# A change to a kernel

A Trainium2 kernel in raw Bass. Each change is traced through the code before it is run; then its result is given, and at the end why.

## The inputs

From the reference program:

~~~python
kernel_name = 'mk_lm_tower_d2_tok_ids512_r4_9b88ed'
~~~

The reference program's inputs, by name, type and shape:

~~~text
x: int32 [4, 512]
L0_tok_token_emb: float32 [128, 128]
L0_tok_time_lin_w: float32 [64]
L0_tok_time_lin_b: float32 [64]
L0_tok_time_w: float32 [64]
L0_tok_time_b: float32 [64]
L0_tok_vel_w1: float32 [64]
L0_tok_vel_b1: float32 [64]
L0_tok_vel_w2: float32 [128, 64]
L0_tok_vel_b2: float32 [128]
L0_tok_vel_ln_g: float32 [128]
L0_tok_vel_ln_b: float32 [128]
L0_tok_dur_lin_w: float32 [64]
L0_tok_dur_lin_b: float32 [64]
L0_tok_dur_w: float32 [64]
L0_tok_dur_b: float32 [64]
L0_attn_Wq: float32 [1024, 128]
L0_attn_Wk: float32 [1024, 128]
L0_attn_Wv: float32 [1024, 128]
L0_attn_Wu: float32 [128, 1024]
L0_ffn_gfc1_w: float32 [128, 128]
L0_ffn_gfc1_b: float32 [128]
L0_ffn_gfc2_w: float32 [8, 128]
L0_ffn_gfc2_b: float32 [8]
L0_ffn_W1: float32 [512, 128]
L0_ffn_b1: float32 [512]
L0_ffn_W2: float32 [128, 512]
L0_ffn_b2: float32 [128]
L0_ffn_ln_g: float32 [128]
L0_ffn_ln_b: float32 [128]
L0_ffn_tv_W1: float32 [8, 512, 128]
L0_ffn_tv_b1: float32 [8, 512]
L0_ffn_tv_W2: float32 [8, 128, 512]
L0_ffn_tv_b2: float32 [8, 128]
L0_ffn_tv_ln_g: float32 [8, 128]
L0_ffn_tv_ln_b: float32 [8, 128]
L1_attn_w_q: float32 [128, 512]
L1_attn_w_k: float32 [128, 512]
L1_attn_w_v: float32 [128, 512]
L1_attn_w_out: float32 [512, 128]
L1_attn_b_out: float32 [128]
L1_ffn_w1: float32 [64, 128, 256]
L1_ffn_b1: float32 [64, 256]
L1_ffn_w2: float32 [64, 256, 128]
L1_ffn_b2: float32 [64, 128]
L1_ffn_router_w: float32 [128, 64]
L1_ffn_router_b: float32 [64]
~~~

## The kernel

This version passes the check below. Parts that the changes do not touch are left out, as marked.

~~~python
import math
import concourse.bass as bass
from concourse import mybir
from contextlib import ExitStack
F32 = mybir.dt.float32
F32R = mybir.dt.float32r
BF16 = mybir.dt.bfloat16
I32 = mybir.dt.int32
ALU = mybir.AluOpType
ACT = mybir.ActivationFunctionType
AX = mybir.AxisListType
B, S, D = 4, 512, 128
T = B * S
NC = T // 512
H = 8
DH1 = 64
F0 = 512
E0 = 8
E, HF, TOPK = 64, 256, 42
DROP = E - TOPK
PADS = -DROP % 8
VC = 6
LN_EPS = 1e-5
LAG = 3
P0 = 4 * F0 // 2 + 5
C_ID, C_ONES, C_MASK = 0, 128, 256
C_IDX, C_POS, C_POW, C_INC, C_VN, C_TN = 384, 390, 392, 424, 456, 496
C_ALL = 498
R_LW, R_LB, R_W, R_B, R_B2, R_G, R_BETA, R_ALL = 0, 128, 256, 384, 512, 640, 768, 896
K_VW1, K_VB1, K_GB1, K_LNG, K_LNB, K_TVG, K_TVB, K_BOUT, K_ALL = 0, 1, 2, 3, 4, 5, 13, 21, 22
def vocabulary_tower(nc, tok, consts, rows, cols, emb, vel_w2t, a0, gfc1t, gfc2t, gfc2b, ffn, a1, rw, rb, ew, eb2,
                     comb_dram, out):
    ctx = ExitStack()
    with ctx:
        def sb(name, shape, dt):
            return ctx.enter_context(nc.sbuf_tensor(name, shape, dt))
        def sem(name):
            return ctx.enter_context(nc.semaphore(name))
        HT = sb("residual", [128, T], F32)
        XN = sb("normed", [128, T], F32)
        XHI = sb("normed_hi", [128, T], F32R)
        XLO = sb("normed_lo", [128, T], F32R)
        CS = sb("constants", [128, C_ALL], F32)
        RW_ = sb("row_params", [128, R_ALL], F32)
        CP = sb("col_params", [128, K_ALL], F32)
        V2T = sb("vel_w2t", [64, 128], F32)
        IDB = sb("ident_bf16", [128, 128], BF16)
        MKB = sb("mask_bf16", [128, 128], BF16)
        FA = sb("arena_f32", [128, 21568], F32)
        RA = sb("arena_f32r", [128, 17408], F32R)
        SM = sb("small", [128, 256], F32)
        def fa(at, n):
            return FA[:, at:at + n]
        def ra(at, n):
            return RA[:, at:at + n]
        ident = CS[:, C_ID:C_ID + 128]
        mean_w = CS[:, C_ONES:C_ONES + 128]
        mask = CS[:, C_MASK:C_MASK + 128]
        SQ = [fa(512 * i, 512) for i in range(NC)]
        TOKI = fa(2048, 2048).bitcast(I32)
        TOKF = fa(4096, 2048)
        TAB = fa(19501, 768)
        PH = fa(20269, 384)
        KQ = fa(20653, 384)
        VE = fa(21037, 128)
        VH = fa(21165, 40)
        VSQ = fa(21205, 128)
        THI, TLO = ra(0, 768), ra(768, 768)
        OH = [ra(11264 + 2048 * i, 2048) for i in range(2)]
        PB = [fa(2048 + 2048 * i, 2048).rearrange("p (i t) -> p i t", i=4) for i in range(2)]
        WL = fa(6144, 4096).rearrange("p (w c) -> p w c", w=4)
        XTM = ra(0, 4096)
        MN = ra(4096, 4096)
        XTB = ra(8192, 1024)
        QHI = [ra(11264 + 1024 * i, 512) for i in range(2)]
        QLO = [ra(11776 + 1024 * i, 512) for i in range(2)]
        PTHI = [ra(13312 + 1024 * i, 512) for i in range(2)]
        PTLO = [ra(13824 + 1024 * i, 512) for i in range(2)]
        OHI = [ra(15360 + 1024 * i, 512) for i in range(2)]
        OLO = [ra(15872 + 1024 * i, 512) for i in range(2)]
        NMAX = SM[:, 0:8]
        DEN = SM[:, 8:16]
        RDEN = SM[:, 16:24]
        TV = fa(10240, 9 * P0).rearrange("p (e c) -> p e c", e=9)
        WM = [fa(2048 + P0 * i, P0) for i in range(2)]
        H1F = [fa(4106 + 512 * i, 512) for i in range(2)]
        RES = [fa(19501 + 512 * i, 512) for i in range(2)]
        GF1 = fa(20525, 128)
        GF2 = fa(20653, 8)
        GF2B = fa(20661, 8)
        GMB = fa(20669, 128)
        G1HI, G1LO = ra(0, 128), ra(128, 128)
        WSP = [ra(11264 + 2048 * i, 2048) for i in range(2)]
        H1HI = [ra(15360 + 1024 * i, 512) for i in range(2)]
        H1LO = [ra(15872 + 1024 * i, 512) for i in range(2)]
        GS = SM[:, 24:28]
        G = SM[:, 32:64].rearrange("p (b e) -> p b e", b=B)
        LNG, LNB = SM[:, 64:65], SM[:, 65:66]
        WRAW = [fa(6144 + 514 * i, 514) for i in range(2)]
        HG = [fa(2048 + 1024 * i, 1024) for i in range(4)]
        CB = [fa(10240 + 2048 * i, 2048) for i in range(2)]
        CT = FA[0:E, 14336:14336 + T]
        LG = fa(16384, 1024).rearrange("p (c e) -> p c e", c=16)
        PR = fa(17408, 1024).rearrange("p (c e) -> p c e", c=16)
        CW = fa(18432, 1024).rearrange("p (c e) -> p c e", c=16)
        KP = fa(19456, 1024).rearrange("p (c e) -> p c e", c=16)
        LW = fa(20480, 16 * (E + PADS)).rearrange("p (c e) -> p c e", c=16)
        RWT = fa(9220, E)
        RBT = fa(9284, E)
        EB2 = FA[0:E, 9348:9348 + 128]
        HHI = [ra(1024 * i, 1024) for i in range(2)]
        HLO = [ra(2048 + 1024 * i, 1024) for i in range(2)]
        WHI = [ra(4096 + 1024 * i, 512) for i in range(2)]
        WLO = [ra(4608 + 1024 * i, 512) for i in range(2)]
# ... lines 115 to 120 left out
        EPS = SM[:, 144:145]
        ONE = CS[:, C_POW:C_POW + 1]
        TN = CS[:, C_TN:C_TN + 2]
        O1, O2, SEM_, SEMC = SM[:, 148:149], SM[:, 149:150], SM[:, 150:151], SM[:, 151:152]
        VM, VV, VS, VR = SM[:, 152:153], SM[:, 153:154], SM[:, 154:155], SM[:, 155:156]
        RSTD = SM[:, 168:184]
        TVS, T8 = SM[:, 156:158], SM[:, 160:168]
        PS = ctx.enter_context(nc.psum_tensor("banks", [128, 8 * 512], F32))
        def bank(i, n=1):
            return PS[:, 512 * i:512 * (i + n)]
        ld = {k: sem("ld_" + k) for k in ("tok", "const", "rows", "a0", "a1", "ffn", "moe")}
        dve_seq = sem("dve_seq")
        names = """tok_split onehot onehot_used tab_phase tab_sin vel_gelu vel_e vel_sq vel_std emb_tab emb_mm emb_out
            bf_ready eps_ready
            ln_mean ln_xc ln_sq ln_var ln_std ln_rstd ln_bc ln_out ln_src x_hi x_lo
            xt_mm xt_hi xt_lo mn_mm mn_hi mn_lo
            rden p_pool zero_banks xtb_hi xtb_lo q_mm q_hi q_lo s_mm nmax exp p_done pt_mm pt_hi pt_lo av o_hi o_lo y_mm y_add
            gate_w gate_mm gate_sum gate_bc gate_g gate_done mod w_hi w_lo h1_mm h1_act h1_lo y0_mm res0 lnp
            ffn_out logit_mm router dist inv_sum pair comb comb_t comb_s comb_bc comb_b comb_out
            wsplit h_mm gelu scaled hh hl down final out_done""".split()
        s = {k: sem(k) for k in names}
        wld = [sem(f"ld_expert{i}") for i in range(2)]
        cbd = [sem(f"ld_comb{i}") for i in range(2)]
        block = ctx.enter_context(nc.Block())
        def three(pe, o, w_hi, w_lo, x_hi, x_lo, start, stop, **kw):
            pe.matmul(o, w_hi, x_hi, start=start, stop=False, **kw)
            pe.matmul(o, w_hi, x_lo, start=False, stop=False, **kw)
            return pe.matmul(o, w_lo, x_hi, start=False, stop=stop, **kw)
        def bchunk(t, c):
            return t[:, 512 * c:512 * (c + 1)]
        ORDER = [[3, 2, 1, 0], [0, 1, 2, 3]]
        SBANK = [0, 1, 2, 5]
        def seen(layer, c):
            return 128 * (c + 1) if layer == 0 else 512
        def first_query(layer, j):
            return 128 * j if layer == 0 else 0
        @block.sync
        def _(sp):
            sp.dma_start(TOKI, tok.partition_broadcast(128)).then_inc(ld["tok"], 16)
            sp.dma_start(CS[:, :], consts).then_inc(ld["const"], 16)
            sp.dma_start(CP[:, :], cols).then_inc(ld["rows"], 16)
            sp.dma_start(RW_[:, :], rows.partition_broadcast(128)).then_inc(ld["rows"], 16)
            sp.dma_start(TAB[:, 0:128], emb).then_inc(ld["rows"], 16)
            sp.dma_start(V2T[:, :], vel_w2t).then_inc(ld["rows"], 16)
            sp.dma_start(WL, a0).then_inc(ld["a0"], 16)
            sp.dma_start(TV, ffn.rearrange("e p c -> p e c")).then_inc(ld["ffn"], 16)
            sp.wait_ge(s["emb_out"], 4)
            sp.dma_start(GF1, gfc1t).then_inc(ld["ffn"], 16)
            sp.dma_start(GF2, gfc2t).then_inc(ld["ffn"], 16)
            sp.dma_start(GF2B, gfc2b.partition_broadcast(128)).then_inc(ld["ffn"], 16)
            sp.wait_ge(s["mn_lo"], H)
            sp.wait_ge(s["mn_hi"], H)
# ... lines 173 to 178 left out
            def weights(e, i):
                sp.dma_start(WRAW[i], ew[bass.ds(e, 1), :, :].rearrange("o p c -> (o p) c")).then_inc(wld[i], 16)
            def shares(e, i):
                sp.dma_start(CB[i], comb_dram[bass.ds(e, 1), :].rearrange("o t -> (o t)").partition_broadcast(128))\
                    .then_inc(cbd[i], 16)
# ... lines 184 to 189 left out
            def expert(e, i):
                sp.wait_ge(s["gelu"], 4 * (e - 1))
                weights(e, i)
                sp.wait_ge(s["scaled"], 4 * (e - 1))
                shares(e, i)
# ... lines 195 to 201 left out
        def _(pool):
            def split_x(n):
                for c in range(NC):
                    pool.wait_ge(s["x_hi"], NC * n + c + 1)
                    nc.gpsimd.tensor_tensor(bchunk(XLO, c), bchunk(XN, c), bchunk(XHI, c).bitcast(F32), ALU.subtract)\
                        .then_inc(s["x_lo"], 1)
            def attention(layer):
                w = [seen(layer, c) for c in ORDER[layer]]
                with pool.Fori(0, B) as b:
                    for h in range(H):
                        for c in range(3):
                            i = h % 2
                            pool.wait_ge(s["rden"], 4 * (H * B * layer + H * b + h) + c + 1)
                            nc.gpsimd.tensor_tensor(PB[i][:, c, 0:w[c]], PB[i][:, c, 0:w[c]],
                                                    RDEN[:, 4 * i + c:4 * i + c + 1].to_broadcast([128, w[c]]),
                                                    ALU.mult).then_inc(s["p_pool"], 1)
            split_x(0)
            attention(0)
            split_x(1)
            for m in range(4 * B):
                pool.wait_ge(s["h1_act"], m + 1)
                nc.gpsimd.tensor_tensor(H1LO[m % 2], H1F[m % 2], H1HI[m % 2].bitcast(F32), ALU.subtract)\
                    .then_inc(s["h1_lo"], 1)
            split_x(2)
            attention(1)
            split_x(3)
            def split_weights(e, i):
                pool.wait_ge(wld[i], 8 * (e - i) + 16)
                nc.gpsimd.tensor_tensor(WHI[i], WRAW[i][:, 0:512], ONE.to_broadcast([128, 512]), ALU.mult)\
                    .then_inc(s["pair"], 1)
                pool.wait_ge(s["pair"], e + 1)
                nc.gpsimd.tensor_tensor(WLO[i], WRAW[i][:, 0:512], WHI[i].bitcast(F32), ALU.subtract)\
                    .then_inc(s["wsplit"], 1)
            for e in range(2):
                split_weights(e, e)
            with pool.Fori(1, E // 2) as pair:
                for i in range(2):
                    pool.wait_ge(s["down"], 4 * (2 * pair + i) - 4)
                    split_weights(2 * pair + i, i)
        @block.scalar
        def _(act):
            A = nc.scalar.activation
            act.wait_ge(ld["rows"], 64)
            act.wait_ge(ld["const"], 16)
            A(VH[0:64], CS[0:64, C_VN:C_VN + 40], ACT.Gelu, bias=CP[0:64, K_VB1:K_VB1 + 1],
              scale=CP[0:64, K_VW1:K_VW1 + 1]).then_inc(s["vel_gelu"], 1)
            act.wait_ge(s["tab_phase"], 1)
            tab = TAB.rearrange("p (k d) -> p k d", k=VC)
# ... lines 250 to 254 left out
            for c in range(NC):
                act.wait_ge(s["emb_mm"], c + 1)
                A(bchunk(HT, c), bank(c), ACT.Copy).then_inc(s["emb_out"], 1)
            def norm(n, split=None):
                def square(c):
                    act.wait_ge(s["ln_xc"], NC * n + c + 1)
                    A(SQ[c], bchunk(XN, c), ACT.Square).then_inc(s["ln_sq"], 1)
                def root(c):
                    act.wait_ge(s["ln_var"], NC * n + c + 1)
                    A(RSTD[:, 4 * c:4 * c + 4], bank(4 + c)[:, 0:4], ACT.Sqrt, bias=EPS)\
                        .then_inc(s["ln_std"], 1)
                for c in range(NC):
                    square(c)
                    if c >= 1:
                        root(c - 1)
                root(NC - 1)
                if split is not None:
                    for c in range(NC):
                        act.wait_ge(s["ln_out"], NC * n + c + 1)
                        A(bchunk(XHI, c), bchunk(XN, c), ACT.Copy).then_inc(s["x_hi"], 1)
            def tokens_out(layer):
                for c in range(NC):
                    act.wait_ge(s["xt_mm"], NC * layer + c + 1)
                    A(XTM[:, 1024 * c:1024 * c + 512], bank(4 + c), ACT.Copy).then_inc(s["xt_hi"], 1)
            def head_matrices(layer):
                scale = 1 / math.sqrt(D) if layer == 0 else 1 / math.sqrt(DH1)
                for h in range(H):
                    act.wait_ge(s["mn_mm"], H * layer + h + 1)
                    A(MN[:, 512 * h:512 * h + 128], bank(h % 4)[:, 0:128], ACT.Copy, scale=scale)
                    A(MN[:, 512 * h + 256:512 * h + 384], bank(h % 4)[:, 128:256], ACT.Copy).then_inc(s["mn_hi"], 1)
            def attention(layer):
                w = [seen(layer, c) for c in ORDER[layer]]
                lo = [first_query(layer, j) for j in ORDER[layer]]
                def query(n, i):
                    act.wait_ge(s["q_mm"], n)
                    A(QHI[i], bank(0), ACT.Copy).then_inc(s["q_hi"], 1)
                query((H * B + 1) * layer + 1, 0)
                def step(b, h, first, second):
                    i, v = h % 2, H * b + h
                    one, two = H * B * layer + v, (H * B + 1) * layer + v
                    def part(j):
                        act.wait_ge(s["pt_mm"], 4 * two + j + 1)
                        if j >= 2:
                            act.wait_ge(s["av"], 4 * two + j - 1)
                        A(PTHI[j % 2][:, lo[j]:512], bank(3 + j % 2)[:, lo[j]:512], ACT.Copy).then_inc(s["pt_hi"], 1)
                    def exps(c):
                        act.wait_ge(s["nmax"], 4 * one + c + 1)
                        A(PB[i][:, c, 0:w[c]], bank(SBANK[c])[:, 0:w[c]], ACT.Exp, bias=NMAX[:, 4 * i + c:4 * i + c + 1],
                          accum_out=DEN[:, 4 * i + c:4 * i + c + 1]).then_inc(s["exp"], 1)
                    if second:
                        part(0)
                        part(1)
                    if first:
                        exps(0)
                        exps(1)
                    if second:
                        part(2)
                    if first:
                        exps(2)
                    if second:
                        part(3)
                    if first:
                        query(two + 2, 1 - i)
                        exps(3)
                    if second:
                        act.wait_ge(s["av"], 4 * two + 4)
                        A(OHI[1 - i], bank(6), ACT.Copy).then_inc(s["o_hi"], 1)
                    if first and h == 0:
                        A(XTB[:, 0:512], XTM.bitcast(F32)[:, bass.ds(1024 * b, 512)], ACT.Copy).then_inc(s["xtb_hi"], 1)
                with act.Fori(0, B) as b:
                    for h in range(H):
                        step(b, h, True, True)
                step(B, 0, False, True)
                step(B, 1, False, False)
            norm(0, 0)
            head_matrices(0)
            tokens_out(0)
            attention(0)
            norm(1, 1)
            act.wait_ge(ld["ffn"], 64)
            A(G1HI, GF1, ACT.Copy).then_inc(s["gate_w"], 1)
            for b in range(B):
                act.wait_ge(s["gate_mm"], b + 1)
                A(fa(512 * b, 512), bank(4 + b), ACT.Relu, bias=CP[:, K_GB1:K_GB1 + 1], accum_out=GS[:, b:b + 1])\
                    .then_inc(s["gate_sum"], 1)
            for b in range(B):
                act.wait_ge(s["mod"], b + 1)
                if b >= 2:
                    act.wait_ge(s["y0_mm"], 4 * (b - 1))
                A(WSP[b % 2][:, 0:1024], WM[b % 2][:, 0:1024], ACT.Copy).then_inc(s["w_hi"], 1)
                for j in range(4):
                    m = 4 * b + j
                    act.wait_ge(s["h1_mm"], m + 1)
                    if m >= 2:
                        act.wait_ge(s["h1_lo"], m - 1)
                        act.wait_ge(s["y0_mm"], m - 1)
                    b1 = WM[b % 2][:, 1024 + j:1025 + j]
                    A(H1F[j % 2], bank(j % 2), ACT.Relu, bias=b1)
                    A(H1HI[j % 2], bank(j % 2), ACT.Relu, bias=b1).then_inc(s["h1_act"], 1)
            norm(2)
            norm(3, 2)
            head_matrices(1)
            tokens_out(1)
            attention(1)
            norm(4, 3)
            act.wait_ge(s["router"], 1)
            for c in range(16):
                ins = A(PR[:, c, :], LG[:, c, :], ACT.Exp, accum_out=RS16[:, c:c + 1])
            ins.then_inc(s["dist"], 1)
            act.wait_ge(s["inv_sum"], 1)
            act.wait_ge(s["dist"], 1)
# ... lines 366 to 369 left out
            def hi_part(m, k):
                act.wait_ge(s["scaled"], m + 1)
                if not isinstance(m, int) or m >= 2:
                    act.wait_ge(s["down"], m - 1)
                A(HHI[k % 2], HG[k % 4], ACT.Copy).then_inc(s["hh"], 1)
            for k in range(4):
                act.wait_ge(s["h_mm"], k + 1)
                A(HG[k % 4], bank(4 + 2 * (k % 2), 2), ACT.Gelu, bias=WRAW[0][:, 512 + k // 2:513 + k // 2])\
                    .then_inc(s["gelu"], 1)
            for c in range(NC):
                act.wait_ge(s["comb_t"], c + 1)
                A(CT[:, 512 * c:512 * (c + 1)], bank(c)[0:E], ACT.Copy).then_inc(s["comb_s"], 1)
            for c in range(NC):
                act.wait_ge(s["comb_bc"], c + 1)
                A(bchunk(CB[0], c), bank(4 + c), ACT.Copy).then_inc(s["comb_b"], 1)
            for k in range(3):
                hi_part(k, k)
            def expert(e, i):
                for k in range(4):
                    m = 4 * e + k
                    act.wait_ge(s["h_mm"], m + 1)
                    act.wait_ge(s["hl"], m - 3)
                    g = A(HG[k % 4], bank(4 + 2 * (k % 2), 2), ACT.Gelu, bias=WRAW[i][:, 512 + k // 2:513 + k // 2])
                    g.then_inc(s["gelu"], 1)
                    hi_part(m - 1, k + 3)
# ... lines 395 to 400 left out
        def _(dve):
            V = nc.vector
            seq = [0]
            def link(ins):
                seq[0] += 1
                ins.then_inc(dve_seq, 1)
                dve.wait_ge(dve_seq, seq[0])
# ... lines 408 to 451 left out
            link(V.reduce_sum(VR[0:40], VSQ[0:40], AX.X))
            V.tensor_scalar(VV[0:40], VR[0:40], 1.0 / D, None, ALU.mult).then_inc(s["vel_sq"], 1)
            dve.wait_ge(s["vel_std"], 1)
            link(V.reciprocal(VS[0:40], VS[0:40]))
# ... lines 456 to 459 left out
            link(V.tensor_copy(THI, TAB))
            V.tensor_tensor(TLO, TAB, THI.bitcast(F32), ALU.subtract).then_inc(s["emb_tab"], 1)
            for k in range(VC):
                if k >= 2:
                    dve.wait_ge(s["onehot_used"], k - 1)
                V.tensor_scalar(OH[k % 2], TOKF, CS[:, C_IDX + k:C_IDX + k + 1], None, ALU.is_equal)\
                    .then_inc(s["onehot"], 1)
            def norm(n, src):
                def center(c):
                    dve.wait_ge(s["ln_mean"], NC * n + c + 1)
                    V.tensor_tensor(bchunk(XN, c), bchunk(src, c), bank(c), ALU.subtract).then_inc(s["ln_xc"], 1)
                def invert(c):
                    dve.wait_ge(s["ln_std"], NC * n + c + 1)
                    V.reciprocal(RSTD[:, 4 * c:4 * c + 4], RSTD[:, 4 * c:4 * c + 4]).then_inc(s["ln_rstd"], 1)
                def scale(c):
                    dve.wait_ge(s["ln_bc"], NC * n + c + 1)
                    V.tensor_tensor(bchunk(XN, c), bchunk(XN, c), bank(c), ALU.mult).then_inc(s["ln_out"], 1)
                for c in range(NC):
                    center(c)
                invert(0)
                for c in range(NC):
                    if c + 1 < NC:
                        invert(c + 1)
                    scale(c)
            def tokens_out(layer):
                for c in range(NC):
                    dve.wait_ge(s["xt_hi"], NC * layer + c + 1)
                    V.tensor_tensor(XTM[:, 1024 * c + 512:1024 * (c + 1)], bank(4 + c),
                                    XTM[:, 1024 * c:1024 * c + 512].bitcast(F32), ALU.subtract).then_inc(s["xt_lo"], 1)
            def head_matrices(layer):
                scale = 1 / math.sqrt(D) if layer == 0 else 1 / math.sqrt(DH1)
                for h in range(H):
                    dve.wait_ge(s["mn_hi"], H * layer + h + 1)
                    V.scalar_tensor_tensor(MN[:, 512 * h + 128:512 * h + 256], bank(h % 4)[:, 0:128], scale,
                                           MN[:, 512 * h:512 * h + 128].bitcast(F32), ALU.mult, ALU.subtract)
                    V.tensor_tensor(MN[:, 512 * h + 384:512 * h + 512], bank(h % 4)[:, 128:256],
                                    MN[:, 512 * h + 256:512 * h + 384].bitcast(F32), ALU.subtract)\
                        .then_inc(s["mn_lo"], 1)
            def attention(layer):
                w = [seen(layer, c) for c in ORDER[layer]]
                lo = [first_query(layer, j) for j in ORDER[layer]]
                V.memset(XTB.bitcast(F32), 0.0)
                V.memset(OHI[0].bitcast(F32), 0.0).then_inc(s["o_hi"], 1)
                V.memset(PB[1][:, 0:3, :], 0.0).then_inc(s["p_pool"], 3)
                V.memset(PB[1][:, 3, :], 0.0).then_inc(s["p_done"], 1)
                def query(n, i):
                    dve.wait_ge(s["q_hi"], n)
                    V.tensor_tensor(QLO[i], bank(0), QHI[i].bitcast(F32), ALU.subtract).then_inc(s["q_lo"], 1)
                query((H * B + 1) * layer + 1, 0)
                dve.wait_ge(s["zero_banks"], layer + 1)
                def step(b, h, first, second):
                    i, v = h % 2, H * b + h
                    one, two = H * B * layer + v, (H * B + 1) * layer + v
                    def part(j):
                        dve.wait_ge(s["pt_hi"], 4 * two + j + 1)
                        V.tensor_tensor(PTLO[j % 2][:, lo[j]:512], bank(3 + j % 2)[:, lo[j]:512],
                                        PTHI[j % 2][:, lo[j]:512].bitcast(F32), ALU.subtract).then_inc(s["pt_lo"], 1)
                    def top(c):
                        dve.wait_ge(s["s_mm"], 4 * one + c + 1)
                        V.tensor_reduce(NMAX[:, 4 * i + c:4 * i + c + 1], bank(SBANK[c])[:, 0:w[c]], AX.X, ALU.max,
                                        negate=True).then_inc(s["nmax"], 1)
                    def over(c):
                        col = slice(4 * i + c, 4 * i + c + 1)
                        dve.wait_ge(s["exp"], 4 * one + c + 1)
                        V.reciprocal(RDEN[:, col], DEN[:, col]).then_inc(s["rden"], 1)
                    if first:
                        top(0)
                    dve.wait_ge(s["o_hi"], (H * B + 2) * layer + v + 1)
                    V.tensor_tensor(OLO[i], bank(6), OHI[i].bitcast(F32), ALU.subtract).then_inc(s["o_lo"], 1)
                    if first:
                        top(1)
# ... lines 531 to 533 left out
                    if h == 1:
                        at = bass.ds(512 * ((b + B - 1) % B), 512) if not isinstance(b, int) else slice(1536, 2048)
                        dve.wait_ge(s["y_mm"], (B + 1) * layer + b + 1)
                        V.tensor_tensor(HT[:, at], bank(7), HT[:, at], ALU.add).then_inc(s["y_add"], 1)
                    if first:
                        over(0)
# ... lines 540 to 547 left out
                    if first:
# ... lines 549 to 552 left out
                        V.tensor_scalar(PB[i][:, 3, 0:w[3]], PB[i][:, 3, 0:w[3]], RDEN[:, 4 * i + 3:4 * i + 4], None,
                                        ALU.mult).then_inc(s["p_done"], 1)
                    if first and h == 0:
                        dve.wait_ge(s["av"], 4 * two + 4)
# ... lines 557 to 559 left out
                    for h in range(H):
                        step(b, h, True, True)
                step(B, 0, False, True)
                step(B, 1, False, False)
            norm(0, HT)
            head_matrices(0)
            tokens_out(0)
            attention(0)
            norm(1, HT)
            dve.wait_ge(s["gate_w"], 1)
            V.tensor_tensor(G1LO, GF1, G1HI.bitcast(F32), ALU.subtract).then_inc(s["gate_w"], 1)
            for b in range(B):
                dve.wait_ge(s["gate_sum"], b + 1)
                if b:
                    dve.wait_ge(s["gate_g"], b)
                V.tensor_scalar(GMB, GS[:, b:b + 1].to_broadcast([128, 128]), 1.0 / S, None, ALU.mult)\
                    .then_inc(s["gate_bc"], 1)
                dve.wait_ge(s["gate_g"], b + 1)
                link(V.tensor_tensor(G[:, b, :], bank(0)[:, 8 * b:8 * b + 8], GF2B, ALU.add))
            for col, base, o in ((K_TVG, K_LNG, LNG), (K_TVB, K_LNB, LNB)):
                link(V.tensor_scalar(T8, CP[:, col:col + E0], CP[:, base:base + 1], None, ALU.subtract))
                link(V.reduce_sum(TVS[:, 0:1], T8, AX.X))
                link(V.scalar_tensor_tensor(o, TVS[:, 0:1], 0.03, CP[:, base:base + 1], ALU.mult, ALU.add))
            def modulate(b):
                if b >= 2:
                    dve.wait_ge(s["res0"], b - 1)
                    dve.wait_ge(s["h1_act"], 4 * (b - 1))
                for e in range(E0):
                    ins = V.scalar_tensor_tensor(WM[b % 2], TV[:, 1 + e, :], G[:, b, e:e + 1],
                                                 TV[:, 0, :] if e == 0 else WM[b % 2], ALU.mult, ALU.add)
                    if e < E0 - 1:
                        link(ins)
                ins.then_inc(s["mod"], 1)
            def finish(b):
                dve.wait_ge(s["y0_mm"], 4 * (b + 1))
                V.scalar_tensor_tensor(bchunk(XN, b), bank(2 + b % 2), WM[b % 2][:, 1028:1029], bchunk(XN, b),
                                       ALU.add, ALU.add).then_inc(s["res0"], 1)
            for b in range(B):
                modulate(b)
                dve.wait_ge(s["w_hi"], b + 1)
                V.tensor_tensor(WSP[b % 2][:, 1024:2048], WM[b % 2][:, 0:1024], WSP[b % 2][:, 0:1024].bitcast(F32),
                                ALU.subtract).then_inc(s["w_lo"], 1)
                if b >= 1:
                    finish(b - 1)
            finish(B - 1)
            norm(2, XN)
            for c in range(NC):
                dve.wait_ge(s["ln_out"], NC * 2 + c + 1)
                link(V.tensor_scalar(bchunk(XN, c), bchunk(XN, c), LNG, LNB, ALU.mult, ALU.add))
                ins = V.tensor_tensor(bchunk(HT, c), bchunk(HT, c), bchunk(XN, c), ALU.add)
                ins.then_inc(s["ffn_out"], 1)
            norm(3, HT)
            head_matrices(1)
            tokens_out(1)
            attention(1)
            dve.wait_ge(s["y_add"], 2 * (B + 1))
            for c in range(NC):
                V.tensor_scalar(bchunk(HT, c), bchunk(HT, c), CP[:, K_BOUT:K_BOUT + 1], None, ALU.add)\
                    .then_inc(s["ln_src"], 1)
            norm(4, HT)
            dve.wait_ge(s["logit_mm"], 1)
            dve.wait_ge(ld["moe"], 48)
            def over(x):
                return x.unsqueeze(2).to_broadcast([128, 16, E])
# ... lines 624 to 627 left out
            link(V.tensor_tensor(LG, LG, over(MX16), ALU.subtract))
            V.tensor_scalar(LG, LG, -87.33654, None, ALU.max).then_inc(s["router"], 1)
            dve.wait_ge(s["router"], 1)
            link(V.tensor_scalar(LW[:, :, 0:E], LG, -1.0, None, ALU.mult))
# ... lines 632 to 645 left out
            def share(q):
                cw, col = CW[:, 4 * q:4 * q + 4, :], slice(4 * q, 4 * q + 4)
                dve.wait_ge(dve_seq, seq[0])
                dve.wait_ge(s["dist"], q + 2)
                link(V.scalar_tensor_tensor(cw, LW[:, 4 * q:4 * q + 4, 0:E], 0.0, cw, ALU.is_ge, ALU.mult))
                link(V.reduce_sum(D16[:, col], cw, AX.X))
                link(V.reciprocal(D16[:, col], D16[:, col]))
                V.tensor_tensor(cw, cw, D16[:, col].unsqueeze(2).to_broadcast([128, 4, E]), ALU.mult)\
                    .then_inc(s["comb"], 1)
# ... lines 655 to 657 left out
            link(V.reciprocal(RP16, RS16))
            V.tensor_scalar(NRP16, RP16, -1.0, None, ALU.mult).then_inc(s["inv_sum"], 1)
            drop(2)
            share(0)
# ... lines 662 to 665 left out
            def lo_part(m, k):
                dve.wait_ge(s["hh"], m + 1)
                V.tensor_tensor(HLO[k % 2], HG[k % 4], HHI[k % 2].bitcast(F32), ALU.subtract).then_inc(s["hl"], 1)
            def weigh(m, k, i):
                dve.wait_ge(s["gelu"], m + 1)
                V.tensor_tensor(HG[k % 4], HG[k % 4], CB[i][:, 1024 * (k % 2):1024 * (k % 2) + 1024], ALU.mult)\
                    .then_inc(s["scaled"], 1)
            def expert(e, i, first=False):
                for k in range(4):
                    m = 4 * e + k
                    if first and k == 0:
                        dve.wait_ge(s["comb_b"], NC)
                    elif k == 0:
                        dve.wait_ge(cbd[i], 8 * (e + i))
                    weigh(m, k, i)
                    if not (first and k == 0):
                        lo_part(m - 1, k + 3)
# ... lines 683 to 689 left out
            for c in range(NC):
                V.tensor_tensor(bchunk(HT, c), bchunk(HT, c), bank(c), ALU.add).then_inc(s["final"], 1)
        @block.tensor
        def _(pe):
# ... lines 694 to 697 left out
            for k in range(VC):
                pe.wait_ge(s["onehot"], k + 1)
                for c in range(NC):
                    o = bank(c)
# ... lines 702 to 708 left out
            def norm(n, src, ready):
                def var(c):
                    pe.wait_ge(s["ln_sq"], NC * n + c + 1)
                    for j in range(4):
                        ins = pe.matmul(bank(4 + c)[:, j:j + 1], SQ[c][:, 128 * j:128 * (j + 1)], mean_w[:, 0:1],
                                        start=True, stop=True)
                    ins.then_inc(s["ln_var"], 1)
                def spread(c):
                    pe.wait_ge(s["ln_rstd"], NC * n + c + 1)
                    for j in range(4):
                        ins = pe.matmul(bank(c)[:, 128 * j:128 * (j + 1)],
                                        RSTD[:, 4 * c + j:4 * c + j + 1].to_broadcast([128, 128]), ident, start=True,
                                        stop=True)
                    ins.then_inc(s["ln_bc"], 1)
                for c in range(NC):
                    ready(c)
                    pe.matmul(bank(c), mean_w, bchunk(src, c), start=True, stop=True).then_inc(s["ln_mean"], 1)
                for c in range(NC):
                    var(c)
                    if c >= 1:
                        spread(c - 1)
                spread(NC - 1)
            def tokens_out(layer):
                n = 0 if layer == 0 else 3
                for c in range(NC):
                    pe.wait_ge(s["ln_out"], NC * n + c + 1)
                    for j in range(4):
                        ins = pe.transpose(bank(4 + c)[:, 128 * j:128 * (j + 1)],
                                           XN[:, 512 * c + 128 * j:512 * c + 128 * (j + 1)], ident)
                    ins.then_inc(s["xt_mm"], 1)
            def head_matrices(layer):
                k = 128 if layer == 0 else DH1
                pe.wait_ge(ld["a0" if layer == 0 else "a1"], 16)
                pe.wait_ge(s["ln_out"], NC * (1 if layer == 0 else 4))
                for h in range(H):
                    if h >= 4:
                        pe.wait_ge(s["mn_lo"], H * layer + h - 3)
                    hs = slice(128 * h, 128 * (h + 1))
                    pe.matmul(bank(h % 4)[:, 0:128], WL[0:k, 0, hs], WL[0:k, 1, hs], start=True, stop=True)
                    pe.matmul(bank(h % 4)[:, 128:256], WL[0:k, 2, hs], WL[0:k, 3, hs], start=True, stop=True)\
                        .then_inc(s["mn_mm"], 1)
            def attention(layer):
                pe.wait_ge(s["x_lo"], NC * (1 if layer == 0 else 3))
                pe.wait_ge(s["mn_lo"], H * (layer + 1))
                pe.wait_ge(s["xt_lo"], NC * (layer + 1))
                def query(b, h):
                    m = MN[:, 512 * h:512 * h + 256]
                    at = bass.ds(512 * b, 512)
                    three(pe, bank(0), m[:, 0:128], m[:, 128:256], XHI[:, at], XLO[:, at], True, True)\
                        .then_inc(s["q_mm"], 1)
                query(0, 0)
                pe.wait_ge(s["p_done"], (H * B + 1) * layer + 1)
                pe.matmul(bank(7), XTB[:, 0:128], XTB[:, 0:512], start=True, stop=False, skip_group_check=True)
                pe.matmul(bank(6), XTB[:, 0:128], XTB[:, 0:512], start=True, stop=True).then_inc(s["zero_banks"], 1)
                def step(b, h, first, second):
                    i, v = h % 2, H * b + h
                    one, two = H * B * layer + v, (H * B + 1) * layer + v
                    def turn(k):
                        j = ORDER[layer][k]
                        if layer == 0:
                            pe.wait_ge(s["p_pool"], 3 * (one + layer) + min(k + 1, 3))
                        elif k == 0:
                            pe.wait_ge(s["p_pool"], 3 * (one + layer + 1))
                        if k == (3 if layer == 0 else 0):
                            pe.wait_ge(s["p_done"], one + layer + 1)
                        if k >= 2:
                            pe.wait_ge(s["pt_lo"], 4 * two + k - 1)
# ... lines 776 to 779 left out
                    def scores(k):
# ... lines 781 to 784 left out
                        elif h == 0:
                            pe.wait_ge(s["p_done"], one + layer + 1)
                        else:
                            pe.wait_ge(s["exp"], 4 * (one - 1) + k + 1)
# ... lines 789 to 796 left out
                        pe.matmul(o, QHI[i][:, qs], xl, start=False, stop=False)
                        pe.matmul(o, QLO[i][:, qs], xh, start=False, stop=True).then_inc(s["s_mm"], 1)
                    def mix(k):
                        j = ORDER[layer][k]
# ... lines 801 to 811 left out
                    def project():
                        g = (h - 2) % H
                        pe.wait_ge(s["o_lo"], (H * B + 2) * layer + v + 1)
                        if g == 0:
                            pe.wait_ge(s["y_add"], (B + 1) * layer + b + 1)
                        n = MN[:, 512 * g + 256:512 * g + 512]
                        ins = three(pe, bank(7), n[:, 0:128], n[:, 128:256], OHI[i], OLO[i], g == 0, g == H - 1,
                                    skip_group_check=True)
                        if g == H - 1:
                            ins.then_inc(s["y_mm"], 1)
# ... lines 822 to 843 left out
                    for h in range(H):
                        step(b, h, True, True)
                step(B, 0, False, True)
                step(B, 1, False, False)
            norm(0, HT, lambda c: pe.wait_ge(s["emb_out"], NC))
            head_matrices(0)
            tokens_out(0)
            attention(0)
            norm(1, HT, lambda c: pe.wait_ge(s["y_add"], B + 1))
            pe.wait_ge(s["x_lo"], 2 * NC)
            pe.wait_ge(s["gate_w"], 2)
            for b in range(B):
                three(pe, bank(4 + b), G1HI, G1LO, bchunk(XHI, b), bchunk(XLO, b), True, True).then_inc(s["gate_mm"], 1)
            for b in range(B):
                pe.wait_ge(s["gate_bc"], b + 1)
                pe.matmul(bank(0)[:, 8 * b:8 * b + 8], GMB, GF2, start=True, stop=True).then_inc(s["gate_g"], 1)
            def up(m):
                b, j = m // 4, m % 4
                if j == 0:
                    pe.wait_ge(s["w_lo"], b + 1)
                if m >= 2:
                    pe.wait_ge(s["h1_act"], m - 1)
                w = WSP[b % 2]
                three(pe, bank(m % 2), w[:, 128 * j:128 * (j + 1)], w[:, 1024 + 128 * j:1024 + 128 * (j + 1)],
                      bchunk(XHI, b), bchunk(XLO, b), True, True).then_inc(s["h1_mm"], 1)
            def down0(m):
                b, j = m // 4, m % 4
                if j == 0 and b >= 2:
                    pe.wait_ge(s["res0"], b - 1)
                pe.wait_ge(s["h1_lo"], m + 1)
                w = WSP[b % 2]
                three(pe, bank(2 + b % 2), w[:, 512 + 128 * j:512 + 128 * (j + 1)],
                      w[:, 1536 + 128 * j:1536 + 128 * (j + 1)], H1HI[m % 2], H1LO[m % 2], j == 0, j == 3)\
                    .then_inc(s["y0_mm"], 1)
            for m in range(4 * B + 2):
                if m < 4 * B:
                    up(m)
                if m >= 2:
                    down0(m - 2)
            norm(2, XN, lambda c: pe.wait_ge(s["res0"], B))
            norm(3, HT, lambda c: pe.wait_ge(s["ffn_out"], c + 1))
            head_matrices(1)
            tokens_out(1)
            attention(1)
            norm(4, HT, lambda c: pe.wait_ge(s["ln_src"], c + 1))
            pe.wait_ge(ld["moe"], 48)
            for c in range(16):
                if c % 4 == 0:
                    pe.wait_ge(s["ln_out"], 4 * NC + c // 4 + 1)
                ins = pe.matmul(PS[:, 2048 + E * c:2048 + E * (c + 1)], XN[:, 128 * c:128 * (c + 1)], RWT, start=True,
                                stop=True)
            ins.then_inc(s["logit_mm"], 1)
            def rise(m, k, i):
                if not isinstance(m, int) or m >= 2:
                    pe.wait_ge(s["gelu"], m - 1)
                f = slice(128 * (k // 2), 128 * (k // 2 + 1))
                for j in range(2):
                    c = 2 * (k % 2) + j
                    ins = three(pe, bank(4 + 2 * (k % 2) + j), WHI[i][:, f], WLO[i][:, f], bchunk(XHI, c), bchunk(XLO, c),
                                True, True)
                ins.then_inc(s["h_mm"], 1)
            def fall(m, k, i, last=False):
                pe.wait_ge(s["hl"], m + 1)
                f = slice(256 + 128 * (k // 2), 256 + 128 * (k // 2 + 1))
                for j in range(2):
                    c = 2 * (k % 2) + j
                    h = slice(512 * j, 512 * (j + 1))
                    ins = three(pe, bank(c), WHI[i][:, f], WLO[i][:, f], HHI[k % 2][:, h], HLO[k % 2][:, h], False, last,
                                skip_group_check=True)
                ins.then_inc(s["down"], 1)
            def expert(e, i):
                pe.wait_ge(s["wsplit"], e + 1)
                for k in range(4):
                    rise(4 * e + k, k, i)
                    fall(4 * e + k - LAG, (k - LAG) % 4, i if k >= LAG else 1 - i)
            pe.wait_ge(s["x_lo"], 4 * NC)
            pe.wait_ge(s["wsplit"], 1)
            pe.wait_ge(s["router"], 1)
            for k in range(4):
                rise(k, k, 0)
            for c in range(NC):
# ... lines 925 to 927 left out
                ins.then_inc(s["comb_t"], 1)
                pe.wait_ge(s["gelu"], 3 if c < 2 else 4)
                for j in range(4):
                    ins = pe.matmul(bank(4 + c)[:, 128 * j:128 * (j + 1)], CW[:, 4 * c + j, 0:1].to_broadcast([128, 128]),
# ... lines 932 to 944 left out
def kernel(**inputs):
# ... lines 946 to 976 left out
    def by_head(w, n):
        return w.reshape(H, n, -1).transpose(1, 0, 2).reshape(n, -1)
# ... lines 979 to 982 left out
    def modulated(w1, w2, b1, b2):
        return np.concatenate([w1.T, w2.T.reshape(4, 128, D).transpose(1, 0, 2).reshape(128, -1),
                               b1.reshape(4, 128).T, b2[:, None]], 1)
# ... lines 986 to 999 left out
    args = [nc.dram_tensor("in_" + k, v.shape, mybir.dt.from_np(v.dtype), kind="ExternalInput").ap()
            for k, v in given.items()]
    comb = nc.dram_tensor("comb", (E, T), F32, kind="Internal").ap()
    out = nc.dram_tensor("out", (D, T), F32, kind="ExternalOutput").ap()
# ... lines 1004 to 1007 left out
~~~

## The check

Each version is built for the chip and then run in the instruction-level simulator with its race detector on. The run must end, and the outputs must be finite and agree with the reference within bounds. A version can fail by a data race, a semaphore race, a deadlock, NaN or inf, wrong values, a read of memory that it has not written, or a refusal by the build. The simulator fills memory that was never written with NaN and refuses most reads of bytes that still belong to an earlier tile. The race detector takes semaphore waits and drains, with what follows from them, as order. Queue order serves between TensorE's matmuls and transposes, except in the row-tile case below; on another engine it does not order a compute instruction's write after an earlier compute instruction's read, whatever the distance. It also counts as data races, when nothing orders them, two engines on one PSUM bank and 32-partition quadrant, reads included; two matmuls from different row tiles of one tiling mode into one bank and quadrant; and two Pool instructions in which different Q7 cores both read or both write the same 16 partitions, the cores being counted from each operand's start partition. A wait on an engine's compute instruction covers its earlier compute instructions. Most reads of SBUF or PSUM bytes last written under another tensor's name are refused, padding included.

## Change 1, to the kernel above

~~~diff
--- before.py
+++ after.py
@@ -22,6 +22,7 @@
 VC = 6
 LN_EPS = 1e-5
 LAG = 3
+POOL_W = 256
 P0 = 4 * F0 // 2 + 5
 C_ID, C_ONES, C_MASK = 0, 128, 256
 C_IDX, C_POS, C_POW, C_INC, C_VN, C_TN = 384, 390, 392, 424, 456, 496
@@ -135,7 +136,7 @@
             ln_mean ln_xc ln_sq ln_var ln_std ln_rstd ln_bc ln_out ln_src x_hi x_lo
             xt_mm xt_hi xt_lo mn_mm mn_hi mn_lo
             rden p_pool zero_banks xtb_hi xtb_lo q_mm q_hi q_lo s_mm nmax exp p_done pt_mm pt_hi pt_lo av o_hi o_lo y_mm y_add
-            gate_w gate_mm gate_sum gate_bc gate_g gate_done mod w_hi w_lo h1_mm h1_act h1_lo y0_mm res0 lnp
+            gate_w gate_mm gate_sum gate_bc gate_g gates mod_seq mod w_hi w_lo h1_mm h1_act h1_lo y0_mm res0 lnp
             ffn_out logit_mm router dist inv_sum pair comb comb_t comb_s comb_bc comb_b comb_out
             wsplit h_mm gelu scaled hh hl down final out_done""".split()
         s = {k: sem(k) for k in names}
@@ -215,13 +216,38 @@
                             nc.gpsimd.tensor_tensor(PB[i][:, c, 0:w[c]], PB[i][:, c, 0:w[c]],
                                                     RDEN[:, 4 * i + c:4 * i + c + 1].to_broadcast([128, w[c]]),
                                                     ALU.mult).then_inc(s["p_pool"], 1)
+            def zero_heads():
+                nc.gpsimd.memset(XTB.bitcast(F32), 0.0)
+                nc.gpsimd.memset(OHI[0].bitcast(F32), 0.0).then_inc(s["o_hi"], 1)
+                nc.gpsimd.memset(PB[1][:, 0:3, :], 0.0).then_inc(s["p_pool"], 3)
+                nc.gpsimd.memset(PB[1][:, 3, :], 0.0).then_inc(s["p_done"], 1)
+            pool.wait_ge(s["onehot"], VC)
+            zero_heads()
             split_x(0)
             attention(0)
             split_x(1)
+            def modulate(b, terms):
+                if 0 in terms:
+                    pool.wait_ge(s["gates"], b + 1)
+                    if b >= 2:
+                        pool.wait_ge(s["w_lo"], b - 1)
+                w = WM[b % 2][:, 0:POOL_W]
+                for e in terms:
+                    if e:
+                        pool.wait_ge(s["mod_seq"], E0 * b + e)
+                    ins = nc.gpsimd.scalar_tensor_tensor(w, TV[:, 1 + e, 0:POOL_W], G[:, b, e:e + 1],
+                                                         TV[:, 0, 0:POOL_W] if e == 0 else w, ALU.mult, ALU.add)
+                    ins.then_inc(s["mod_seq"], 1)
+            modulate(0, range(E0))
             for m in range(4 * B):
                 pool.wait_ge(s["h1_act"], m + 1)
                 nc.gpsimd.tensor_tensor(H1LO[m % 2], H1F[m % 2], H1HI[m % 2].bitcast(F32), ALU.subtract)\
                     .then_inc(s["h1_lo"], 1)
+                if m < 4 * (B - 1):
+                    modulate(m // 4 + 1, range(2 * (m % 4), 2 * (m % 4) + 2))
+            pool.wait_ge(s["y0_mm"], 4 * B)
+            pool.wait_ge(s["h1_lo"], 4 * B)
+            zero_heads()
             split_x(2)
             attention(1)
             split_x(3)
@@ -331,6 +357,7 @@
             tokens_out(0)
             attention(0)
             norm(1, 1)
+            head_matrices(1)
             act.wait_ge(ld["ffn"], 64)
             A(G1HI, GF1, ACT.Copy).then_inc(s["gate_w"], 1)
             for b in range(B):
@@ -339,6 +366,7 @@
                     .then_inc(s["gate_sum"], 1)
             for b in range(B):
                 act.wait_ge(s["mod"], b + 1)
+                act.wait_ge(s["mod_seq"], E0 * (b + 1))
                 if b >= 2:
                     act.wait_ge(s["y0_mm"], 4 * (b - 1))
                 A(WSP[b % 2][:, 0:1024], WM[b % 2][:, 0:1024], ACT.Copy).then_inc(s["w_hi"], 1)
@@ -353,7 +381,6 @@
                     A(H1HI[j % 2], bank(j % 2), ACT.Relu, bias=b1).then_inc(s["h1_act"], 1)
             norm(2)
             norm(3, 2)
-            head_matrices(1)
             tokens_out(1)
             attention(1)
             norm(4, 3)
@@ -498,10 +525,6 @@
             def attention(layer):
                 w = [seen(layer, c) for c in ORDER[layer]]
                 lo = [first_query(layer, j) for j in ORDER[layer]]
-                V.memset(XTB.bitcast(F32), 0.0)
-                V.memset(OHI[0].bitcast(F32), 0.0).then_inc(s["o_hi"], 1)
-                V.memset(PB[1][:, 0:3, :], 0.0).then_inc(s["p_pool"], 3)
-                V.memset(PB[1][:, 3, :], 0.0).then_inc(s["p_done"], 1)
                 def query(n, i):
                     dve.wait_ge(s["q_hi"], n)
                     V.tensor_tensor(QLO[i], bank(0), QHI[i].bitcast(F32), ALU.subtract).then_inc(s["q_lo"], 1)
@@ -566,27 +589,26 @@
             tokens_out(0)
             attention(0)
             norm(1, HT)
+            head_matrices(1)
             dve.wait_ge(s["gate_w"], 1)
             V.tensor_tensor(G1LO, GF1, G1HI.bitcast(F32), ALU.subtract).then_inc(s["gate_w"], 1)
-            for b in range(B):
+            def gates(b):
                 dve.wait_ge(s["gate_sum"], b + 1)
                 if b:
                     dve.wait_ge(s["gate_g"], b)
                 V.tensor_scalar(GMB, GS[:, b:b + 1].to_broadcast([128, 128]), 1.0 / S, None, ALU.mult)\
                     .then_inc(s["gate_bc"], 1)
                 dve.wait_ge(s["gate_g"], b + 1)
-                link(V.tensor_tensor(G[:, b, :], bank(0)[:, 8 * b:8 * b + 8], GF2B, ALU.add))
-            for col, base, o in ((K_TVG, K_LNG, LNG), (K_TVB, K_LNB, LNB)):
-                link(V.tensor_scalar(T8, CP[:, col:col + E0], CP[:, base:base + 1], None, ALU.subtract))
-                link(V.reduce_sum(TVS[:, 0:1], T8, AX.X))
-                link(V.scalar_tensor_tensor(o, TVS[:, 0:1], 0.03, CP[:, base:base + 1], ALU.mult, ALU.add))
+                V.tensor_tensor(G[:, b, :], bank(0)[:, 8 * b:8 * b + 8], GF2B, ALU.add).then_inc(s["gates"], 1)
             def modulate(b):
                 if b >= 2:
                     dve.wait_ge(s["res0"], b - 1)
                     dve.wait_ge(s["h1_act"], 4 * (b - 1))
+                dve.wait_ge(s["gates"], b + 1)
+                w = WM[b % 2][:, POOL_W:P0]
                 for e in range(E0):
-                    ins = V.scalar_tensor_tensor(WM[b % 2], TV[:, 1 + e, :], G[:, b, e:e + 1],
-                                                 TV[:, 0, :] if e == 0 else WM[b % 2], ALU.mult, ALU.add)
+                    ins = V.scalar_tensor_tensor(w, TV[:, 1 + e, POOL_W:P0], G[:, b, e:e + 1],
+                                                 TV[:, 0, POOL_W:P0] if e == 0 else w, ALU.mult, ALU.add)
                     if e < E0 - 1:
                         link(ins)
                 ins.then_inc(s["mod"], 1)
@@ -594,13 +616,21 @@
                 dve.wait_ge(s["y0_mm"], 4 * (b + 1))
                 V.scalar_tensor_tensor(bchunk(XN, b), bank(2 + b % 2), WM[b % 2][:, 1028:1029], bchunk(XN, b),
                                        ALU.add, ALU.add).then_inc(s["res0"], 1)
+            gates(0)
             for b in range(B):
                 modulate(b)
+                if b == 0:
+                    for c in range(1, B):
+                        gates(c)
+                if b >= 1:
+                    finish(b - 1)
                 dve.wait_ge(s["w_hi"], b + 1)
                 V.tensor_tensor(WSP[b % 2][:, 1024:2048], WM[b % 2][:, 0:1024], WSP[b % 2][:, 0:1024].bitcast(F32),
                                 ALU.subtract).then_inc(s["w_lo"], 1)
-                if b >= 1:
-                    finish(b - 1)
+            for col, base, o in ((K_TVG, K_LNG, LNG), (K_TVB, K_LNB, LNB)):
+                link(V.tensor_scalar(T8, CP[:, col:col + E0], CP[:, base:base + 1], None, ALU.subtract))
+                link(V.reduce_sum(TVS[:, 0:1], T8, AX.X))
+                link(V.scalar_tensor_tensor(o, TVS[:, 0:1], 0.03, CP[:, base:base + 1], ALU.mult, ALU.add))
             finish(B - 1)
             norm(2, XN)
             for c in range(NC):
@@ -609,7 +639,6 @@
                 ins = V.tensor_tensor(bchunk(HT, c), bchunk(HT, c), bchunk(XN, c), ALU.add)
                 ins.then_inc(s["ffn_out"], 1)
             norm(3, HT)
-            head_matrices(1)
             tokens_out(1)
             attention(1)
             dve.wait_ge(s["y_add"], 2 * (B + 1))
@@ -739,7 +768,7 @@
             def head_matrices(layer):
                 k = 128 if layer == 0 else DH1
                 pe.wait_ge(ld["a0" if layer == 0 else "a1"], 16)
-                pe.wait_ge(s["ln_out"], NC * (1 if layer == 0 else 4))
+                pe.wait_ge(s["ln_out"], NC * (layer + 1))
                 for h in range(H):
                     if h >= 4:
                         pe.wait_ge(s["mn_lo"], H * layer + h - 3)
@@ -850,9 +879,10 @@
             tokens_out(0)
             attention(0)
             norm(1, HT, lambda c: pe.wait_ge(s["y_add"], B + 1))
-            pe.wait_ge(s["x_lo"], 2 * NC)
+            head_matrices(1)
             pe.wait_ge(s["gate_w"], 2)
             for b in range(B):
+                pe.wait_ge(s["x_lo"], NC + b + 1)
                 three(pe, bank(4 + b), G1HI, G1LO, bchunk(XHI, b), bchunk(XLO, b), True, True).then_inc(s["gate_mm"], 1)
             for b in range(B):
                 pe.wait_ge(s["gate_bc"], b + 1)
@@ -875,14 +905,14 @@
                 three(pe, bank(2 + b % 2), w[:, 512 + 128 * j:512 + 128 * (j + 1)],
                       w[:, 1536 + 128 * j:1536 + 128 * (j + 1)], H1HI[m % 2], H1LO[m % 2], j == 0, j == 3)\
                     .then_inc(s["y0_mm"], 1)
-            for m in range(4 * B + 2):
-                if m < 4 * B:
-                    up(m)
-                if m >= 2:
-                    down0(m - 2)
+            for b in range(B):
+                up(4 * b)
+                for m in range(4 * b, 4 * b + 4):
+                    if m < 4 * b + 3:
+                        up(m + 1)
+                    down0(m)
             norm(2, XN, lambda c: pe.wait_ge(s["res0"], B))
             norm(3, HT, lambda c: pe.wait_ge(s["ffn_out"], c + 1))
-            head_matrices(1)
             tokens_out(1)
             attention(1)
             norm(4, HT, lambda c: pe.wait_ge(s["ln_src"], c + 1))
~~~

### Trace

1. The hunks, in order.
- `POOL_W = 256`: a new column bound.
- Semaphore names: `gate_done` goes; `gates` and `mod_seq` come.
- Pool: `zero_heads` (XTB, OHI[0], PB[1]; increments `o_hi`, `p_pool`, `p_done`) is called twice; `modulate` writes WM columns 0:256, with two terms after each of the first twelve H1LO subtractions.
- ACT: `head_matrices(1)` moves up behind norm 1; there is a `mod_seq` wait before WSP.
- DVE: the four memsets leave `attention`; `gates(b)` splits out; `modulate` covers 256:1029; `finish(b - 1)` moves ahead of the `w_hi` wait; the LNG/LNB block moves later.
- PE: `head_matrices(1)` moves and waits `ln_out` at NC * (layer + 1); `x_lo` waits are per chunk; up/down0 runs by sample.

2. Arena map, in fp32 columns of FA. PB[0] is 2048:4096 and PB[1] is 4096:6144. P0 = 4 * 512 // 2 + 5 = 1029, so WM[0] is 2048:3077 and WM[1] is 3077:4106. H1F is 4106:5130, WL 6144:10240, TV 10240:19501, and TOKF 4096:6144. In RA, XTB is 8192:9216, OHI[0] and H1HI[0] are both 15360:15872, OH is 11264:15360, MN 4096:8192. PB[1] therefore overlaps TOKF, H1F and the last ten columns of WM[1].

3. First `zero_heads`: can it hit live token data? Pool has `pool.wait_ge(s["onehot"], VC)`, that is 6, and the six `is_equal` instructions are the printed readers of TOKF. OHI[0] starts at 15360, where OH ends; XTB lies outside THI/TLO (0:1536). This call is ordered.

4. Do the moved increments make a wait ambiguous in layer 0? PE waits `p_done` at 1 before the zero-bank matmuls, and the DVE's own `p_done` increments come only after work that follows them. ACT's first `o_hi` comes after `av` reaches 4, downstream of that same wait, and Pool increments `o_hi` before `p_done`. So Pool's increment is always the first. In layer 1 Pool comes after `y0_mm` 16, behind all of layer 0; PE needs 33 + 1 = 34 in `p_done`, which only the second `zero_heads` can supply. The parts of `turn` and `scores` left out are not relied on here.

5. `head_matrices(1)` early. `ln_out` reaches 8 at the end of norm 1, so NC * 2 = 8 is right. Banks 0 to 3 were last read by the DVE `scale`, whose `ln_out` is awaited. Heads 4 to 7 wait `mn_lo` at 8 + h - 3, that is 9 to 12. The next user of bank 0 is the gate matmul behind `gate_bc`, and the DVE issues that after the last `mn_lo`; the wait covers those earlier reads, and the DVE had itself waited for ACT's `mn_hi`. MN (4096:8192) is clear of G1HI, WSP and H1. The load of WL for layer 1 is in lines left out; PE keeps its wait on `ld["a1"]`.

6. Gates. `gates(0)` runs first, then `modulate(0)`, then `gates(1..3)`. GMB is rewritten only after `gate_g` b. PE's next write to bank 0 waits `gate_bc`, which follows the DVE's addition that reads bank 0. `up(0)` waits `w_lo` 1, behind `gates(3)`. No bank conflict arises. Pool reads G[:, b] behind `gates` b + 1.

7. Pool `modulate`. For b = 0, e = 1 waits `mod_seq` 1, up to e = 7 at 7; ACT waits 8. For b = 1 the terms run after m = 0..3 and end at 16. For b = 2 (m = 4..7) the first write waits `w_lo` 1, the last reader of WM[0] columns 0:256 for b = 0, itself behind ACT's `w_hi`. For b = 3 it waits `w_lo` 2. DVE columns 256:1029 do not meet Pool's 0:256. Operands are SBUF only, so Pool's lack of PSUM access does not matter. The Trainium skill does not say whether this fused instruction is available on Pool.

8. Deadlock? ACT's `w_hi` for b = 1 needs `mod_seq` 16, hence `h1_act` 4 at Pool. ACT delivers `h1_act` 4 inside b = 0, with PE `up(3)` needing only `h1_act` 2. PE now finishes `down0(3)` before `up(4)`, so `y0_mm` reaches 4, `finish(0)` on the DVE proceeds, and then its `w_hi` 2 wait is met. The middle trip b = 2 needs `res0` 1 and `h1_act` 4, both past; ACT needs `y0_mm` 4. The last trip b = 3 needs `res0` 2 from `finish(1)`, issued in trip 2. The chain advances.

9. DVE overwrites after its own reads: `modulate(2)` writes WM[0] after the `w_lo` 0 read. `h1_act` 4 follows `h1_mm`, which follows `w_lo` 1, so the read is ordered. The `finish(0)` read of column 1028 is covered by the `res0` 1 wait. Both are sound.

10. Second `zero_heads`: whose reads precede it? Pool waits `pool.wait_ge(s["y0_mm"], 4 * B)` and `pool.wait_ge(s["h1_lo"], 4 * B)`. H1HI[0], lying under OHI[0], was read by PE (covered by `y0_mm` 16) and by Pool itself (covered by `h1_lo` 16). H1F is covered by `h1_lo`. ACT's biases WM[1][:, 1024:1028] are covered because `h1_act` 16 precedes `h1_lo` 16.

11. What of WM[1][:, 1028]? It sits at 3077 + 1028 = 4105, inside PB[1] (4096 up). Its reader for b = 3 is `finish(3)`: `dve.wait_ge(s["y0_mm"], 4 * (b + 1))`, that is 16, and then an addition with `WM[b % 2][:, 1028:1029]` that increments `res0` to 4. Pool's `nc.gpsimd.memset(PB[1][:, 0:3, :], 0.0)` writes columns 4096:5632, column 4105 among them. Both sides are released by the same `y0_mm` 16.

12. Does anything else order these two? Pool's other wait, `h1_lo`, is its own. Pool waits `res0` nowhere; the `x_hi` wait of `split_x(2)`, which would imply it, comes after `zero_heads`. The DVE waits for nothing from Pool between the LNG block and `finish(3)` that follows the memset. Before the change the memsets stood on the DVE in `attention(1)`, well behind norms 2 and 3, which PE enters only after `res0` 4; the move dropped that order. The read and the write are unordered in both directions.

13. Weighing: the conflict of step 11 exists on every schedule for an order-based detector, whichever access comes first in time. If the memset won, the bias of the last sample would be zero, a finite wrong value, but the race is reported first. No earlier fault appeared in the printed lines; the remaining doubt is the builder's acceptance of the Pool instruction. The forecast is a data race between Pool's second PB[1] memset and the DVE's last `finish`.

Verdict before the run: it fails with a data race (chance of passing: 5 in 100).

### Result

The version was refused by the build.

~~~text
ValueError: I-281: Engine Pool is invalid for TensorScalarPtr instruction. Must be DVE. A scalar_tensor_tensor runs only on the Vector engine (DVE), and the compiler refuses the program. Use nc.vector.scalar_tensor_tensor
  line 1034, in kernel: vocabulary_tower(nc, *args, comb, out)
  line 202, in vocabulary_tower: @block.gpsimd
  line 241, in _: modulate(0, range(E0))
  line 238, in modulate: ins = nc.gpsimd.scalar_tensor_tensor(w, TV[:, 1 + e, 0:POOL_W], G[:, b, e:e + 1],
~~~

## Trying a fix

The message refuses `nc.gpsimd.scalar_tensor_tensor`, called from `modulate(0, range(E0))`: it is a TensorScalarPtr instruction, which Pool cannot run. The change moved columns 0:256 of the modulation to Pool with the DVE's fused form; steps 7 and 13 only doubted it. Pool needs two `tensor_tensor` instructions per term, a product and a sum, as its `attention` already broadcasts a column. The product takes 256 columns: 5130:5386 lie between H1F's end (4106 + 1024) and WL at 6144. Both instructions increment `mod_seq`, so a sample adds 16 and ACT must wait for 2 * E0 * (b + 1). The refusal hid the race of steps 11 and 12: the second `zero_heads` overwrites column 4105, which `finish(3)` reads. A Pool wait for `res0` at B orders it and keeps the memsets on Pool.

~~~diff
--- before.py
+++ after.py
@@ -85,4 +85,5 @@
         TV = fa(10240, 9 * P0).rearrange("p (e c) -> p e c", e=9)
         WM = [fa(2048 + P0 * i, P0) for i in range(2)]
+        TERM = fa(5130, POOL_W)
         H1F = [fa(4106 + 512 * i, 512) for i in range(2)]
         RES = [fa(19501 + 512 * i, 512) for i in range(2)]
@@ -234,9 +235,13 @@
                 w = WM[b % 2][:, 0:POOL_W]
                 for e in terms:
-                    if e:
-                        pool.wait_ge(s["mod_seq"], E0 * b + e)
-                    ins = nc.gpsimd.scalar_tensor_tensor(w, TV[:, 1 + e, 0:POOL_W], G[:, b, e:e + 1],
-                                                         TV[:, 0, 0:POOL_W] if e == 0 else w, ALU.mult, ALU.add)
-                    ins.then_inc(s["mod_seq"], 1)
+                    done = 2 * (E0 * b + e)
+                    if done:
+                        pool.wait_ge(s["mod_seq"], done)
+                    nc.gpsimd.tensor_tensor(TERM, TV[:, 1 + e, 0:POOL_W],
+                                            G[:, b, e:e + 1].to_broadcast([128, POOL_W]), ALU.mult)\
+                        .then_inc(s["mod_seq"], 1)
+                    pool.wait_ge(s["mod_seq"], done + 1)
+                    nc.gpsimd.tensor_tensor(w, TERM, TV[:, 0, 0:POOL_W] if e == 0 else w, ALU.add)\
+                        .then_inc(s["mod_seq"], 1)
             modulate(0, range(E0))
             for m in range(4 * B):
@@ -248,4 +253,5 @@
             pool.wait_ge(s["y0_mm"], 4 * B)
             pool.wait_ge(s["h1_lo"], 4 * B)
+            pool.wait_ge(s["res0"], B)
             zero_heads()
             split_x(2)
@@ -367,5 +373,5 @@
             for b in range(B):
                 act.wait_ge(s["mod"], b + 1)
-                act.wait_ge(s["mod_seq"], E0 * (b + 1))
+                act.wait_ge(s["mod_seq"], 2 * E0 * (b + 1))
                 if b >= 2:
                     act.wait_ge(s["y0_mm"], 4 * (b - 1))
~~~

Pool now runs only an instruction form it already used. Each product waits for the previous sum, each sum for its product, and ACT for 16 per sample. The scratch columns follow attention 0 through `gates`; `h1_lo` 16 separates their last use from the memset. `finish(3)` needs nothing from the waiting Pool, so `res0` 4 arrives. The risk left is a use of these columns, or an ordering of the moved `head_matrices(1)`, in left-out lines; passing is likely. Chance of passing: 83 in 100.

The patched version passed the check.

The run confirms, in the simulator and not on a chip, that the build accepts the product and sum on Pool. No run reported the race; that race rests on the printed waits. The patch cures the refusal, at two Pool instructions per term. "Pool now runs only an instruction form it already used" is false: the change's `nc.gpsimd.memset` calls stay too. Returning columns 0:256 to the DVE, which was not run, would also remove the refused calls, but it would take back that part of the change.

## Why change 1 failed

The deciding rule comes from the build's message: a `scalar_tensor_tensor` belongs to the Vector engine alone. Operands, shapes and semaphores play no part, so the first such call stops the build before any race check. Before the change the same call stood on `nc.vector`, where it is legal, as the DVE's call over the remaining columns still is.

On a chip. The build refuses this version, so no program exists and nothing reaches a chip.

The trace in hindsight. Step 7 met the fault and left it open; step 13 then reduced it to "the remaining doubt" and forecast the data race. Its sentence "No earlier fault appeared in the printed lines" is false, since the refused call is printed; the verdict had the failure right and its kind wrong. The build comes before the race detector, so a refused instruction outranks any race. The printed code gave a warning: every `scalar_tensor_tensor` printed before the change was on `nc.vector`, while the compute calls printed for Pool were all `tensor_tensor`. That was grounds for weight on a refusal by the build, though not proof.

The race of steps 11 and 12 was never reached in the failing version, so no run confirms it. By the printed waits, `finish(3)` reads WM[1] column 1028 unordered with the second PB[1] memset. In the patched version `pool.wait_ge(s["res0"], B)` orders the two. That wait also follows `y0_mm` 16 and hence `h1_lo` 16, so the two waits before it are now implied.

To carry over. When a change moves an instruction to another engine, settle first whether that engine accepts it; `scalar_tensor_tensor` on Pool is refused at build, ahead of any race. If no rule at hand settles it and the passing code never issues it there, weigh a refusal as a leading outcome.
